# A change to a kernel

A Trainium2 kernel in Tile. Each change is traced through the code before it is run; then its result is given, and at the end why.

## The inputs

From the reference program:

~~~python
kernel_name = 'mk_sandwich_d2_jaxref_r8_b8f403'
~~~

The reference program's inputs, by name, type and shape:

~~~text
L0_attn_x: float32 [4, 1024, 128]
L0_attn_W_in: float32 [512, 128]
L0_attn_conv_w: float32 [256, 1, 3]
L0_attn_conv_b: float32 [256]
L0_attn_W_xproj: float32 [40, 256]
L0_attn_W_dt: float32 [256, 8]
L0_attn_b_dt: float32 [256]
L0_attn_A_log: float32 [256, 16]
L0_attn_D: float32 [256]
L0_attn_W_out: float32 [128, 256]
L0_ffn_gate_w: float32 [8, 128]
L0_ffn_W1: float32 [8, 128, 512]
L0_ffn_b1: float32 [8, 512]
L0_ffn_W2: float32 [8, 512, 128]
L0_ffn_b2: float32 [8, 128]
L0_ffn_sW1: float32 [128, 512]
L0_ffn_sb1: float32 [512]
L0_ffn_sW2: float32 [512, 128]
L0_ffn_sb2: float32 [128]
L1_attn_Wq: float32 [128, 512]
L1_attn_Wkv: float32 [128, 1024]
L1_attn_Wout: float32 [512, 128]
L1_attn_lambda_q1: float32 [32]
L1_attn_lambda_k1: float32 [32]
L1_attn_lambda_q2: float32 [32]
L1_attn_lambda_k2: float32 [32]
L1_attn_gamma: float32 [64]
L1_ffn_ln1_w: float32 [128]
L1_ffn_ln1_b: float32 [128]
L1_ffn_ln2_w: float32 [128]
L1_ffn_ln2_b: float32 [128]
L1_ffn_smha_sim: float32 [128, 8]
L1_ffn_smha_gates: float32 [8]
L1_ffn_q_proj: float32 [8, 128, 128]
L1_ffn_k_proj: float32 [8, 128, 128]
L1_ffn_v_proj: float32 [8, 128, 128]
L1_ffn_o_proj: float32 [8, 128, 128]
L1_ffn_moe_sim: float32 [128, 8]
L1_ffn_moe_gates: float32 [8]
L1_ffn_w1: float32 [8, 128, 128]
L1_ffn_w2: float32 [8, 128, 128]
~~~

## The kernel

This version passes the check below.

~~~python
import math
from contextlib import ExitStack
import concourse.bass as bass
import concourse.tile as tile
from concourse import mybir
from concourse._compat import with_exitstack
from concourse.masks import make_causal_mask, make_identity
F32 = mybir.dt.float32
AF = mybir.ActivationFunctionType
ALU = mybir.AluOpType
AX = mybir.AxisListType
PSUM = bass.MemoryType.PSUM
DRAM = bass.MemoryType.DRAM
P = 128
B, T, C = 4, 1024, 128
NB = T // P
HALF = 512
LN_EPS = 1e-5
NS, DTR, DE = 16, 8, 256
NPROJ = DTR + 2 * NS
E, FF = 8, 512
NK = FF // P
H, HD = 8, 32
LAMBDA_INIT = 0.8 - 0.6 * math.exp(-0.3 * 1)
RMS_EPS = 1e-8
LAG = 3
V_CW, V_CB, V_BDT, V_D, V_A = 0, 3, 4, 5, 6
NV = V_A + NS
def bc(ap, shape):
    return ap.unsqueeze(len(shape) - 1).to_broadcast(shape)
@with_exitstack
def model_kernel(ctx: ExitStack, tc: tile.TileContext, a: dict, out: bass.AP):
    nc = tc.nc
    const = ctx.enter_context(tc.tile_pool(name="const", bufs=1))
    small = ctx.enter_context(tc.tile_pool(name="small", bufs=3))
    x_d = a["x"].rearrange("b (n p) c -> b p n c", p=P)
    out_d = out.rearrange("b (n p) c -> b p n c", p=P)
    xs = [const.tile([P, NB, C], F32, name=f"x{b}") for b in range(B)]
    nc.sync.dma_start(xs[0], x_d[0])
    wa = tc.alloc_tile_pool(name="wa", bufs=1, side="right")
    def load(pool, name, shape, src, eng):
        t = pool.tile(shape, F32, name=name)
        eng.dma_start(t, src)
        return t
    vec = load(wa, "vec", [P, 2, NV], a["vec"].rearrange("(h p) v -> p h v", p=P), nc.scalar)
    w_in = load(wa, "w_in", [P, 2 * DE], a["w_in"], nc.scalar)
    w_x = load(wa, "w_x", [P, 2, NPROJ], a["w_x"].rearrange("(h p) r -> p h r", p=P), nc.scalar)
    w_dt = load(wa, "w_dt", [DTR, DE], a["w_dt"], nc.scalar)
    w_o = load(wa, "w_o", [P, 2, C], a["w_o"].rearrange("(h p) c -> p h c", p=P), nc.scalar)
    for b in range(1, B):
        nc.sync.dma_start(xs[b], x_d[b])
    gate_w = load(wa, "gate_w", [P, E], a["gate_w"], nc.sync)
    b1 = load(wa, "b1", [P, (E + 1) * NK], a["b1"], nc.sync)
    b2 = load(wa, "b2", [E + 1, C], a["b2"], nc.sync)
    w1 = wa.tile([P, E + 1, FF], F32, name="w1")
    w2 = wa.tile([P, E + 1, NK, C], F32, name="w2")
    nc.sync.dma_start(w1[:, 0:E, :], a["w1"].rearrange("e c f -> c e f"))
    nc.sync.dma_start(w1[:, E, :], a["sw1"])
    nc.sync.dma_start(w2[:, 0:E, :, :], a["w2"].rearrange("e (k p) c -> p e k c", p=P))
    nc.sync.dma_start(w2[:, E, :, :], a["sw2"].rearrange("(k p) c -> p k c", p=P))
    ident = const.tile([P, P], F32, name="ident")
    make_identity(nc, ident)
    eps = const.tile([P, 1], F32, name="eps")
    nc.vector.memset(eps, LN_EPS)
    before = const.tile([P, E, E], F32, name="before")
    nc.vector.memset(before, 0.0)
    for e in range(1, E):
        nc.vector.memset(before[:, e, 0:e], 1.0)
    sel = wa.tile([E + 1, E, P], F32, name="sel")
    nc.vector.tensor_copy(sel, bc(ident[0 : E + 1, 0:E], [E + 1, E, P]))
    def ln_stats(src, n):
        st = small.tile([P, NB, 6], F32, name="ln_st")
        mv = small.tile([P, NB, 2], F32, name="ln_mv")
        for i in range(n):
            nc.vector.bn_stats(st[:, i, :], src[:, i, :])
            nc.vector.bn_aggr(mv[:, i, :], st[:, i, :])
        sd = small.tile([P, NB], F32, name="ln_sd")
        nc.scalar.activation(sd[:, 0:n], mv[:, 0:n, 1], AF.Sqrt, bias=eps)
        rs = small.tile([P, NB], F32, name="ln_rs")
        nc.vector.reciprocal(rs[:, 0:n], sd[:, 0:n])
        return mv, rs
    def layernorm(dst, src, n):
        mv, rs = ln_stats(src, n)
        for i in range(n):
            nc.vector.tensor_scalar(
                dst[:, i, :], src[:, i, :], mv[:, i, 0:1], rs[:, i : i + 1], ALU.subtract, ALU.mult
            )
    def add_layernorm(dst, src, n, pool):
        y = pool.tile([P, n, C], F32, name="ln_y")
        layernorm(y, src, n)
        nc.vector.tensor_tensor(dst, dst, y, ALU.add)
    def transpose_blocks(dst, src, n, pool, tag):
        for g in range(0, n, 4):
            ps = pool.tile([P, HALF], F32, name="tr_ps", tag=tag)
            m = min(4, n - g)
            for i in range(m):
                nc.tensor.transpose(ps[:, i * P : (i + 1) * P], src[:, g + i, :], ident)
            nc.scalar.copy(dst[:, g * P : (g + m) * P], ps[:, 0 : m * P])
    def top2(dst, v, n, pool):
        shape = [P, n, E, E]
        other = v.unsqueeze(2).to_broadcast(shape)
        own = v.unsqueeze(3).to_broadcast(shape)
        gt = pool.tile(shape, F32, name="t2_gt")
        eq = pool.tile(shape, F32, name="t2_eq")
        nc.vector.tensor_tensor(gt, other, own, ALU.is_gt)
        nc.vector.tensor_tensor(eq, other, own, ALU.is_equal)
        nc.vector.tensor_tensor(eq, eq, before.unsqueeze(1).to_broadcast(shape), ALU.mult)
        nc.vector.tensor_tensor(gt, gt, eq, ALU.add)
        rank = pool.tile([P, n, E], F32, name="t2_rank")
        nc.vector.tensor_reduce(rank, gt, AX.X, ALU.add)
        nc.vector.tensor_single_scalar(dst, rank, 2.0, ALU.is_lt)
    def normalized(dst, w, n, pool):
        s = pool.tile([P, n], F32, name="nm_s")
        nc.vector.tensor_reduce(s, w, AX.X, ALU.add)
        r = pool.tile([P, n], F32, name="nm_r")
        nc.vector.reciprocal(r, s)
        nc.vector.tensor_tensor(dst, w, bc(r, [P, n, E]), ALU.mult)
    with ExitStack() as ph:
        p1 = ph.enter_context(tc.tile_pool(name="m1", bufs=1))
        p2 = ph.enter_context(tc.tile_pool(name="m2", bufs=2))
        ps = ph.enter_context(tc.tile_pool(name="m_ps", bufs=4, space=PSUM))
        ps_y = ph.enter_context(tc.tile_pool(name="m_psy", bufs=1, space=PSUM))
        dr = ph.enter_context(tc.tile_pool(name="m_dram", bufs=2, space=DRAM))
        neg_a = wa.tile([P, 2, NS], F32, name="neg_a")
        nc.scalar.activation(neg_a, vec[:, :, V_A : V_A + NS], AF.Exp)
        nc.vector.tensor_scalar_mul(neg_a, neg_a, -1.0)
        for b in range(B):
            xn = p1.tile([P, NB, C], F32, name="m_xn")
            layernorm(xn, xs[b], NB)
            xnT = p1.tile([P, T], F32, name="m_xnT")
            transpose_blocks(xnT, xn, NB, ps, "mps")
            u = p1.tile([P, 2, T + 2], F32, name="m_u")
            nc.gpsimd.memset(u[:, :, 0:1], 0.0)
            nc.gpsimd.memset(u[:, :, T + 1 : T + 2], 0.0)
            zs = p2.tile([P, 2, T], F32, name="m_zs")
            for j in range(4):
                for h in range(2):
                    cols = slice(h * HALF, (h + 1) * HALF)
                    pp = ps.tile([P, HALF], F32, name="m_pp", tag="mps")
                    nc.tensor.matmul(pp, w_in[:, j * P : (j + 1) * P], xnT[:, cols], start=True, stop=True)
                    if j < 2:
                        nc.vector.tensor_copy(u[:, j, 1 + h * HALF : 1 + (h + 1) * HALF], pp)
                    else:
                        nc.scalar.activation(zs[:, j - 2, cols], pp, AF.Silu)
            uc = p2.tile([P, 2, T], F32, name="m_uc")
            for j in range(2):
                cv = p2.tile([P, T], F32, name="m_cv", tag="m_tmp")
                nc.vector.tensor_scalar_mul(cv, u[:, j, 0:T], vec[:, j, V_CW : V_CW + 1])
                for k in range(1, 3):
                    nc.vector.scalar_tensor_tensor(
                        cv, u[:, j, k : k + T], vec[:, j, V_CW + k : V_CW + k + 1], cv, ALU.mult, ALU.add
                    )
                nc.scalar.activation(uc[:, j, :], cv, AF.Silu, bias=vec[:, j, V_CB : V_CB + 1])
            proj = p1.tile([NPROJ, T], F32, name="m_proj")
            for h in range(2):
                cols = slice(h * HALF, (h + 1) * HALF)
                pp = ps.tile([P, HALF], F32, name="m_pp", tag="mps")
                for j in range(2):
                    nc.tensor.matmul(pp[0:NPROJ, :], w_x[:, j, :], uc[:, j, cols], start=j == 0, stop=j == 1)
                nc.scalar.copy(proj[:, cols], pp[0:NPROJ, :])
            bc_d = dr.tile([NPROJ, T], F32, name="m_bcd")
            nc.sync.dma_start(bc_d, proj)
            delta = p2.tile([P, 2, T], F32, name="m_delta")
            du = p2.tile([P, 2, T], F32, name="m_du")
            for j in range(2):
                ex = p2.tile([P, T], F32, name="m_ex", tag="m_tmp")
                lg = p2.tile([P, T], F32, name="m_lg", tag="m_lg", bufs=1)
                bdt = vec[:, j, V_BDT : V_BDT + 1]
                for h in range(2):
                    cols = slice(h * HALF, (h + 1) * HALF)
                    pp = ps.tile([P, HALF], F32, name="m_pp", tag="mps")
                    nc.tensor.matmul(pp, w_dt[:, j * P : (j + 1) * P], proj[0:DTR, cols], start=True, stop=True)
                    nc.scalar.activation(ex[:, cols], pp, AF.Abs, bias=bdt)
                    nc.vector.tensor_scalar(delta[:, j, cols], pp, bdt, 0.0, ALU.add, ALU.max)
                nc.scalar.activation(ex, ex, AF.Exp, scale=-1.0)
                nc.scalar.activation(lg, ex, AF.Ln, bias=1.0)
                nc.vector.tensor_tensor(delta[:, j, :], delta[:, j, :], lg, ALU.add)
                nc.vector.tensor_scalar(lg, ex, 1.0, -1.0, ALU.add, ALU.add)
                nc.vector.tensor_tensor(ex, ex, lg, ALU.subtract)
                nc.vector.tensor_tensor(delta[:, j, :], delta[:, j, :], ex, ALU.add)
                nc.vector.tensor_tensor(du[:, j, :], delta[:, j, :], uc[:, j, :], ALU.mult)
            y_ps = [ps_y.tile([P, T], F32, name=f"m_y{j}") for j in range(2)]
            for n in range(NS):
                bt = p2.tile([P, T], F32, name="m_bt")
                nc.sync.dma_start(bt, bc_d[DTR + n, :].partition_broadcast(P))
                ct = p2.tile([P, T], F32, name="m_ct")
                nc.sync.dma_start(ct, bc_d[DTR + NS + n, :].partition_broadcast(P))
                for j in range(2):
                    da = p2.tile([P, T], F32, name="m_da")
                    nc.scalar.activation(da, delta[:, j, :], AF.Exp, scale=neg_a[:, j, n : n + 1])
                    hb = p2.tile([P, T], F32, name="m_hb")
                    nc.vector.tensor_tensor(hb, du[:, j, :], bt, ALU.mult)
                    hh = p2.tile([P, T], F32, name="m_hh")
                    nc.vector.tensor_tensor_scan(hh, da, hb, 0.0, ALU.mult, ALU.add)
                    nc.vector.tensor_tensor(hb, hh, ct, ALU.mult)
                    for h in range(2):
                        cols = slice(h * HALF, (h + 1) * HALF)
                        nc.tensor.matmul(y_ps[j][:, cols], ident, hb[:, cols], start=n == 0, stop=n == NS - 1)
            y = uc
            for j in range(2):
                nc.vector.scalar_tensor_tensor(
                    y[:, j, :], uc[:, j, :], vec[:, j, V_D : V_D + 1], y_ps[j], ALU.mult, ALU.add
                )
                nc.vector.tensor_tensor(y[:, j, :], y[:, j, :], zs[:, j, :], ALU.mult)
            for g in range(2):
                po = ps.tile([P, 4, C], F32, name="m_po", tag="mps")
                for i in range(4):
                    t0 = (g * 4 + i) * P
                    for j in range(2):
                        nc.tensor.matmul(po[:, i, :], y[:, j, t0 : t0 + P], w_o[:, j, :], start=j == 0, stop=j == 1)
                add_layernorm(xs[b][:, g * 4 : g * 4 + 4, :], po, 4, small)
    wb = ctx.enter_context(tc.tile_pool(name="wb", bufs=1, reuse_waits="tile"))
    w_q = load(wb, "w_q", [P, 2 * H * HD], a["w_q"], nc.sync)
    w_kv = load(wb, "w_kv", [P, 4 * H * HD], a["w_kv"], nc.sync)
    w_out = load(wb, "w_out", [P, 4, C], a["w_out"].rearrange("(k p) c -> p k c", p=P), nc.sync)
    lams = load(wb, "lams", [P, 4, HD], a["lams"].partition_broadcast(P).rearrange("p (k d) -> p k d", k=4), nc.sync)
    gam = load(wb, "gam", [P, 1], a["gam"].unsqueeze(1), nc.sync)
    lnw = load(wb, "lnw", [P, 4, C], a["lnw"].partition_broadcast(P).rearrange("p (k d) -> p k d", k=4), nc.sync)
    sims = load(wb, "sims", [P, 2 * E], a["sims"], nc.sync)
    gates = load(wb, "gates", [P, 2 * E], a["gates"].partition_broadcast(P), nc.sync)
    ew = {}
    for nm in ("q_proj", "k_proj", "v_proj", "o_proj", "e_w1", "e_w2"):
        ew[nm] = load(wb, nm, [P, E, P], a[nm].rearrange("e c h -> c e h"), nc.sync)
    def expert_bcast(combT, e, cols, pool, tag):
        k = combT.shape[0]
        bp = pool.tile([P, HALF], F32, name="eb_ps", tag=tag)
        nc.tensor.matmul(bp, sel[0:k, e, :], combT[:, cols], start=True, stop=True)
        return bp
    def comb_transpose(dst, src, k, pool, tag):
        for g in range(2):
            tp = pool.tile([P, HALF], F32, name="ct_ps", tag=tag)
            for i in range(4):
                nc.tensor.transpose(tp[0:k, i * P : (i + 1) * P], src[:, g * 4 + i, :], ident)
            nc.scalar.copy(dst[:, g * HALF : (g + 1) * HALF], tp[0:k, :])
    with ExitStack() as ph:
        p1 = ph.enter_context(tc.tile_pool(name="f1", bufs=1))
        p2 = ph.enter_context(tc.tile_pool(name="f2", bufs=2))
        p3 = ph.enter_context(tc.tile_pool(name="f3", bufs=3))
        ps_h = ph.enter_context(tc.tile_pool(name="f_psh", bufs=3, space=PSUM))
        ps_b = ph.enter_context(tc.tile_pool(name="f_psb", bufs=2, space=PSUM))
        ps_y = ph.enter_context(tc.tile_pool(name="f_psy", bufs=2, space=PSUM))
        ps_t = ph.enter_context(tc.tile_pool(name="f_pst", bufs=1, space=PSUM))
        for b in range(B):
            xn = p2.tile([P, NB, C], F32, name="f_xn")
            layernorm(xn, xs[b], NB)
            xnT = p2.tile([P, T], F32, name="f_xnT")
            transpose_blocks(xnT, xn, NB, ps_t, "fpt")
            lg = ps_t.tile([P, NB, E], F32, name="f_lg", tag="fpt")
            for i in range(NB):
                nc.tensor.matmul(lg[:, i, :], xnT[:, i * P : (i + 1) * P], gate_w, start=True, stop=True)
            mx = p1.tile([P, NB], F32, name="f_mx")
            nc.vector.tensor_reduce(mx, lg, AX.X, ALU.max)
            pr = p1.tile([P, NB, E], F32, name="f_pr")
            nc.vector.tensor_tensor(pr, lg, bc(mx, [P, NB, E]), ALU.subtract)
            nc.scalar.activation(pr, pr, AF.Exp)
            s2 = p1.tile([P, NB, E], F32, name="f_s2")
            top2(s2, pr, NB, p1)
            nc.vector.tensor_tensor(pr, pr, s2, ALU.mult)
            comb = p1.tile([P, NB, E + 1], F32, name="f_comb")
            nc.vector.memset(comb[:, :, E : E + 1], 1.0)
            normalized(comb[:, :, 0:E], pr, NB, p1)
            combT = p2.tile([E + 1, T], F32, name="f_combT")
            comb_transpose(combT, comb, E + 1, ps_t, "fpt")
            for h in range(2):
                cols = slice(h * HALF, (h + 1) * HALF)
                yp = ps_y.tile([P, HALF], F32, name="f_yp")
                nc.tensor.matmul(yp, b2, combT[:, cols], start=True, stop=False)
                def up(e):
                    ht = p3.tile([P, NK, HALF], F32, name="f_ht")
                    for k in range(NK):
                        hp = ps_h.tile([P, HALF], F32, name="f_hp")
                        nc.tensor.matmul(hp, w1[:, e, k * P : (k + 1) * P], xnT[:, cols], start=True, stop=True)
                        i = e * NK + k
                        nc.scalar.activation(ht[:, k, :], hp, AF.Gelu, bias=b1[:, i : i + 1])
                    if e < E:
                        bp = expert_bcast(combT, e, cols, ps_b, "fpb")
                        nc.vector.tensor_tensor(ht, ht, bp.unsqueeze(1).to_broadcast([P, NK, HALF]), ALU.mult)
                    return ht
                ht = up(0)
                for e in range(E + 1):
                    nxt = up(e + 1) if e < E else None
                    for k in range(NK):
                        nc.tensor.matmul(
                            yp, w2[:, e, k, :], ht[:, k, :], start=False, stop=e == E and k == NK - 1
                        )
                    ht = nxt
                yT = p2.tile([P, 4, P], F32, name="f_yT")
                nc.vector.tensor_copy(yT.rearrange("p a c -> p (a c)"), yp)
                tp = ps_t.tile([P, 4, C], F32, name="f_tp", tag="fpt")
                for i in range(4):
                    nc.tensor.transpose(tp[:, i, :], yT[:, i, :], ident)
                add_layernorm(xs[b][:, h * 4 : h * 4 + 4, :], tp, 4, small)
    wa.release()
    with ExitStack() as ph:
        p1 = ph.enter_context(tc.tile_pool(name="d1", bufs=1))
        p2 = ph.enter_context(tc.tile_pool(name="d2", bufs=2))
        dr = ph.enter_context(tc.tile_pool(name="d_dram", bufs=2, space=DRAM))
        ps_s = ph.enter_context(tc.tile_pool(name="d_pss", bufs=3, space=PSUM))
        ps_v = ph.enter_context(tc.tile_pool(name="d_psv", bufs=2, space=PSUM))
        lm = p1.tile([P, 2, HD], F32, name="d_lm")
        nc.vector.tensor_tensor(lm, lams[:, 0:4:2, :], lams[:, 1:4:2, :], ALU.mult)
        le = p1.tile([P, 2], F32, name="d_le")
        nc.vector.tensor_reduce(le, lm, AX.X, ALU.add)
        nc.scalar.activation(le, le, AF.Exp)
        nlam = p1.tile([P, 1], F32, name="d_nlam")
        nc.vector.tensor_tensor(nlam, le[:, 1:2], le[:, 0:1], ALU.subtract)
        nc.vector.tensor_scalar_add(nlam, nlam, -LAMBDA_INIT)
        for k in range(4):
            nc.vector.tensor_scalar(w_out[:, k, :], w_out[:, k, :], gam, 1.0 - LAMBDA_INIT, ALU.mult, ALU.mult)
        for b in range(B):
            xn = p1.tile([P, NB, C], F32, name="d_xn")
            layernorm(xn, xs[b], NB)
            xnT = p1.tile([P, T], F32, name="d_xnT")
            transpose_blocks(xnT, xn, NB, ps_v, "dpv")
            v = p1.tile([P, NB, 2 * H * HD], F32, name="d_v")
            for i in range(NB):
                pp = ps_v.tile([P, HALF], F32, name="d_pp", tag="dpv")
                nc.tensor.matmul(pp, xnT[:, i * P : (i + 1) * P], w_kv[:, 2 * H * HD :], start=True, stop=True)
                nc.scalar.copy(v[:, i, :], pp)
            oT = p1.tile([P, 4, T], F32, name="d_oT")
            ses = p1.tile([P, NB, H, 2], F32, name="d_ses", bufs=2)
            qk = {}
            def queries_keys(hp):
                for a in range(2):
                    q = p2.tile([P, T], F32, name="d_q", bufs=4)
                    k = p2.tile([P, HALF], F32, name="d_k", bufs=4)
                    qk[2 * hp + a] = q, k
                for w, sc, nm in ((w_q, HD**-0.5, "q"), (w_kv, 1.0, "k")):
                    st = p2.tile([P, T], F32, name=f"d_{nm}s", bufs=1)
                    for c in range(2):
                        cols = slice(c * HALF, (c + 1) * HALF)
                        pp = ps_v.tile([P, HALF], F32, name="d_pp", tag="dpv")
                        nc.tensor.matmul(pp, w[:, hp * P : (hp + 1) * P], xnT[:, cols], start=True, stop=True)
                        nc.vector.tensor_scalar_mul(st[:, cols], pp, sc)
                        if c == 0:
                            yield
                    fl = dr.tile([P, T], F32, name=f"d_{nm}f")
                    nc.sync.dma_start(fl, st)
                    for a in range(2):
                        q, k = qk[2 * hp + a]
                        for s in range(2):
                            src = slice((2 * a + s) * HD, (2 * a + s + 1) * HD)
                            for c in range(2):
                                g = slice((2 * s + c) * HD, (2 * s + c + 1) * HD)
                                if nm == "q":
                                    nc.sync.dma_start(q[g, :], fl[src, :])
                                else:
                                    nc.sync.dma_start(k[g, :], fl[src, c * HALF : (c + 1) * HALF])
                    yield
            class Unit:
                def __init__(self, h, qb, wT):
                    self.h, self.qb, self.wT = h, qb, wT
                    self.sp, self.pe = [], []
                    self.se = ses[:, qb, h, :]
                def products(self):
                    q, k = qk[self.h]
                    for s in range(2):
                        sp = ps_s.tile([P, T], F32, name="d_sp")
                        for c in range(2):
                            g = slice((2 * s + c) * HD, (2 * s + c + 1) * HD)
                            nc.tensor.matmul(
                                sp[:, c * HALF : (c + 1) * HALF],
                                q[g, self.qb * P : (self.qb + 1) * P],
                                k[g, :],
                                start=True,
                                stop=True,
                            )
                        self.sp.append(sp)
                def exponents(self, s):
                    m = small.tile([P, 1], F32, name="d_m", bufs=6)
                    nc.vector.tensor_reduce(m, self.sp[s], AX.X, ALU.max, negate=True)
                    pt = p2.tile([P, T], F32, name=f"d_pt{s}", tag=f"d_pt{s}", bufs=LAG + 2 - s)
                    nc.scalar.activation(pt, self.sp[s], AF.Exp, bias=m, accum_out=self.se[:, s : s + 1])
                    self.pe.append(pt)
                def factor(self):
                    self.cf = small.tile([P, 1], F32, name="d_cf", bufs=6)
                    nc.vector.reciprocal(self.cf, self.se[:, 1:2])
                    nc.vector.tensor_scalar(self.cf, self.cf, self.se[:, 0:1], nlam, ALU.mult, ALU.mult)
                def combined(self):
                    p, p_2 = self.pe
                    if self.h % 2 == 0:
                        nc.gpsimd.tensor_scalar_mul(p_2, p_2, self.cf)
                        nc.gpsimd.tensor_tensor(p, p, p_2, ALU.add)
                    else:
                        nc.vector.scalar_tensor_tensor(p, p_2, self.cf, p, ALU.mult, ALU.add)
                def turned(self):
                    a = self.h % 2
                    for c in range(2):
                        tp = ps_v.tile([P, 4, P], F32, name="d_tp", tag="dpv")
                        for i in range(4):
                            kb = c * 4 + i
                            nc.tensor.transpose(tp[:, i, :], self.pe[0][:, kb * P : (kb + 1) * P], ident)
                        dst = self.wT[:, c * 4 : c * 4 + 4, a, :]
                        if c == 1 and a == 0:
                            nc.vector.tensor_copy(dst, tp)
                        else:
                            nc.scalar.copy(dst, tp)
                def values(self):
                    hp = self.h // 2
                    if self.h % 2 == 0:
                        return
                    op = ps_v.tile([P, P], F32, name="d_op", tag="dpv")
                    for kb in range(NB):
                        for a in range(2):
                            h = 2 * hp + a
                            nc.tensor.matmul(
                                op[a * 64 : (a + 1) * 64, :],
                                v[:, kb, h * 64 : (h + 1) * 64],
                                self.wT[:, kb, a, :],
                                start=kb == 0,
                                stop=kb == NB - 1,
                            )
                    nc.vector.tensor_copy(oT[:, hp, self.qb * P : (self.qb + 1) * P], op)
            for _ in queries_keys(0):
                pass
            with tc.manual_schedule():
                units = []
                for hp in range(H // 2):
                    prep = queries_keys(hp + 1) if hp < H // 2 - 1 else iter(())
                    for qb in range(NB):
                        wT = p2.tile([P, NB, 2, P], F32, name="d_wT")
                        for a in range(2):
                            u = Unit(2 * hp + a, qb, wT)
                            units.append(u)
                            u.products()
                            u.exponents(0)
                            if len(units) > 1:
                                units[-2].factor()
                            u.exponents(1)
                            if len(units) > 1:
                                units[-2].combined()
                            if len(units) > LAG + 1:
                                units[-LAG - 2].values()
                            if len(units) > LAG:
                                units[-LAG - 1].turned()
                            next(prep, None)
                units[-1].factor()
                units[-1].combined()
                units[-LAG - 1].values()
                for u in units[-LAG:]:
                    u.turned()
                    u.values()
            r1 = p1.tile([P, NB, H], F32, name="d_r1")
            nc.vector.reciprocal(r1, ses[:, :, :, 0])
            at = p2.tile([P, NB, H, 2 * HD], F32, name="d_at", bufs=1)
            ss = p1.tile([P, NB, H], F32, name="d_ss")
            for i in range(NB):
                tp = ps_v.tile([P, H, 2 * HD], F32, name="d_tp2", tag="dpv")
                for j in range(4):
                    nc.tensor.transpose(tp[:, 2 * j : 2 * j + 2, :].rearrange("p a c -> p (a c)"), oT[:, j, i * P : (i + 1) * P], ident)
                nc.vector.tensor_tensor(at[:, i, :, :], tp, bc(r1[:, i, :], [P, H, 2 * HD]), ALU.mult)
                sq = p2.tile([P, H, 2 * HD], F32, name="d_sq", tag="d_pt1", bufs=LAG + 1)
                nc.scalar.activation(sq, at[:, i, :, :], AF.Square)
                nc.vector.tensor_reduce(ss[:, i, :], sq, AX.X, ALU.add)
            nc.scalar.activation(ss, ss, AF.Sqrt, scale=1.0 / (2 * HD))
            nc.vector.tensor_scalar_add(ss, ss, RMS_EPS)
            rn = p1.tile([P, NB, H], F32, name="d_rn")
            nc.vector.reciprocal(rn, ss)
            aT = oT
            for i in range(NB):
                nc.vector.tensor_tensor(at[:, i, :, :], at[:, i, :, :], bc(rn[:, i, :], [P, H, 2 * HD]), ALU.mult)
                tp = ps_v.tile([P, 4, P], F32, name="d_tp3", tag="dpv")
                for j in range(4):
                    nc.tensor.transpose(tp[:, j, :], at[:, i, 2 * j : 2 * j + 2, :].rearrange("p a c -> p (a c)"), ident)
                nc.scalar.copy(aT[:, :, i * P : (i + 1) * P], tp)
            for g in range(2):
                po = ps_v.tile([P, 4, C], F32, name="d_po", tag="dpv")
                for i in range(4):
                    t0 = (g * 4 + i) * P
                    for j in range(4):
                        nc.tensor.matmul(po[:, i, :], aT[:, j, t0 : t0 + P], w_out[:, j, :], start=j == 0, stop=j == 3)
                add_layernorm(xs[b][:, g * 4 : g * 4 + 4, :], po, 4, small)
    with ExitStack() as ph:
        p1 = ph.enter_context(tc.tile_pool(name="r1", bufs=1))
        p2 = ph.enter_context(tc.tile_pool(name="r2", bufs=2))
        ps = ph.enter_context(tc.tile_pool(name="r_ps", bufs=4, space=PSUM))
        ps_2 = ph.enter_context(tc.tile_pool(name="r_ps2", bufs=2, space=PSUM))
        causal = p1.tile([P, P], F32, name="causal")
        make_causal_mask(nc, causal, mask_val=-3.0e38)
        ones = p1.tile([P, P], F32, name="ones")
        nc.vector.memset(ones, 1.0)
        sq = p1.tile([P, 2 * E], F32, name="r_sq")
        nc.vector.tensor_tensor(sq, sims, sims, ALU.mult)
        cs = ps.tile([P, 2 * E], F32, name="r_cs", tag="rps")
        nc.tensor.matmul(cs, ones, sq, start=True, stop=True)
        nc.scalar.activation(sq, cs, AF.Sqrt)
        nc.vector.tensor_scalar_max(sq, sq, 1e-12)
        rq = p1.tile([P, 2 * E], F32, name="r_rq")
        nc.vector.reciprocal(rq, sq)
        simn = p1.tile([P, 2 * E], F32, name="r_simn")
        nc.vector.tensor_tensor(simn, sims, rq, ALU.mult)
        nc.scalar.activation(gates, gates, AF.Sigmoid)
        sel4 = p1.tile([P, E, P], F32, name="sel4")
        for g in range(4):
            rows = slice(g * 32, (g + 1) * 32)
            nc.vector.tensor_copy(sel4[rows, :, :], bc(ident[rows, g * 32 : g * 32 + E], [32, E, P]))
        def spread_rows(w, nm):
            wT = p1.tile([P, T], F32, name=nm)
            for g in range(2):
                tp = ps.tile([P, HALF], F32, name="r_tw", tag="rps")
                for i in range(4):
                    nc.tensor.transpose(tp[:, i * P : (i + 1) * P], w[:, g * 4 + i, :, :].rearrange("p a c -> p (a c)"), ident)
                nc.scalar.copy(wT[:, g * HALF : (g + 1) * HALF], tp)
            return wT
        def spread(wT, e, h):
            out = ps_2.tile([P, 2, HALF], F32, name="r_bp", tag="rps2")
            for j in range(2):
                g = (e % 4 + j) * 32
                nc.tensor.matmul(
                    out[:, j, :],
                    sel4[g : g + 32, e + j, :],
                    wT[g : g + 32, h * HALF : (h + 1) * HALF],
                    start=True,
                    stop=True,
                )
            return out
        def weighted(src, wT, h):
            t = p2.tile([P, E, HALF], F32, name="r_ws")
            for e in range(0, E, 2):
                bp = spread(wT, e, h)
                nc.vector.tensor_tensor(
                    t[:, e : e + 2, :], bp, src.unsqueeze(1).to_broadcast([P, 2, HALF]), ALU.mult
                )
            return t
        def affine(t, k):
            for o, op in ((0, ALU.mult), (1, ALU.add)):
                w = lnw[:, k + o, :].unsqueeze(1).to_broadcast([P, NB, C])
                nc.vector.tensor_tensor(t, t, w, op)
        def gating(rw, nT, n, k):
            sq = p1.tile([P, NB, C], F32, name="g_sq")
            nc.scalar.activation(sq, n, AF.Square)
            nn = p1.tile([P, NB], F32, name="g_nn")
            nc.vector.tensor_reduce(nn, sq, AX.X, ALU.add)
            nc.scalar.activation(nn, nn, AF.Sqrt)
            nc.vector.tensor_scalar_max(nn, nn, 1e-12)
            rn = p1.tile([P, NB], F32, name="g_rn")
            nc.vector.reciprocal(rn, nn)
            lp = ps.tile([P, NB, E], F32, name="g_lp", tag="rps")
            for i in range(NB):
                nc.tensor.matmul(lp[:, i, :], nT[:, i * P : (i + 1) * P], simn[:, k * E : (k + 1) * E], start=True, stop=True)
            l = p1.tile([P, NB, E], F32, name="g_l")
            nc.vector.tensor_tensor(l, lp, bc(rn, [P, NB, E]), ALU.mult)
            nc.vector.tensor_tensor(l, l, gates[:, k * E : (k + 1) * E].unsqueeze(1).to_broadcast([P, NB, E]), ALU.subtract)
            on = p1.tile([P, NB, E], F32, name="g_on")
            nc.vector.tensor_single_scalar(on, l, 0.0, ALU.is_gt)
            no = p1.tile([P, NB], F32, name="g_no")
            nc.vector.tensor_reduce(no, on, AX.X, ALU.max)
            nc.vector.tensor_single_scalar(no, no, 0.0, ALU.is_equal)
            t2 = p1.tile([P, NB, E], F32, name="g_t2")
            top2(t2, l, NB, p1)
            nc.vector.tensor_tensor(t2, t2, bc(no, [P, NB, E]), ALU.mult)
            nc.vector.tensor_tensor(on, on, t2, ALU.max)
            nc.vector.tensor_scalar_max(l, l, 0.0)
            nc.scalar.activation(l, l, AF.Exp)
            nc.vector.tensor_tensor(l, l, on, ALU.mult)
            normalized(l, l, NB, p1)
            nc.gpsimd.memset(rw, 0.0)
            nc.gpsimd.tensor_copy(rw[:, :, :, 0:E], l.unsqueeze(2).to_broadcast([P, NB, 4, E]))
        SC = P**-0.5
        for b in range(B):
            xin = p1.tile([P, NB, C], F32, name="r_xin", bufs=2)
            layernorm(xin, xs[b], NB)
            n1 = p1.tile([P, NB, C], F32, name="r_n", bufs=2)
            layernorm(n1, xin, NB)
            affine(n1, 0)
            nT = p1.tile([P, T], F32, name="r_nT", bufs=2)
            transpose_blocks(nT, n1, NB, ps, "rps")
            rw = p1.tile([P, NB, 4, 32], F32, name="r_rw")
            gating(rw, nT, n1, 0)
            wT = spread_rows(rw, "r_wT")
            qkv = {nm: p1.tile([P, T], F32, name=f"r_{nm}") for nm in ("q_proj", "k_proj", "v_proj")}
            for h in range(2):
                cols = slice(h * HALF, (h + 1) * HALF)
                ns = weighted(nT[:, cols], wT, h)
                for nm in ("q_proj", "k_proj", "v_proj"):
                    pp = ps.tile([P, HALF], F32, name="r_pp", tag="rps")
                    for e in range(E):
                        nc.tensor.matmul(pp, ew[nm][:, e, :], ns[:, e, :], start=e == 0, stop=e == E - 1)
                    nc.scalar.copy(qkv[nm][:, cols], pp)
            q, k = qkv["q_proj"], qkv["k_proj"]
            v = p1.tile([P, NB * P], F32, name="r_v", bufs=2)
            transpose_blocks(v, qkv["v_proj"].rearrange("p (n c) -> p n c", c=P), NB, ps, "rps")
            hs = p1.tile([P, NB, C], F32, name="r_hs", bufs=2)
            se = p1.tile([P, NB], F32, name="r_se")
            ri = p1.tile([P, NB], F32, name="r_ri")
            for h in range(2):
                pT = p1.tile([P, NB, 4, P], F32, name="r_pT")
                for qb in range(h * 4, h * 4 + 4):
                    nk = (qb + 1) * P
                    sp = ps_2.tile([P, T], F32, name="r_sp", tag="rps2")
                    for c in range(0, nk, HALF):
                        cols = slice(c, min(c + HALF, nk))
                        nc.tensor.matmul(sp[:, cols], q[:, qb * P : nk], k[:, cols], start=True, stop=True)
                    nc.vector.tensor_tensor(sp[:, qb * P : nk], sp[:, qb * P : nk], causal, ALU.add)
                    m = small.tile([P, 1], F32, name="r_m")
                    nc.vector.tensor_reduce(m, sp[:, 0:nk], AX.X, ALU.max)
                    nc.vector.tensor_scalar_mul(m, m, -SC)
                    pt = p2.tile([P, T], F32, name="r_pt")
                    nc.scalar.activation(pt[:, 0:nk], sp[:, 0:nk], AF.Exp, bias=m, scale=SC, accum_out=se[:, qb : qb + 1])
                    tp = ps_2.tile([P, NB, P], F32, name="r_tp", tag="rps2")
                    for kb in range(qb + 1):
                        nc.tensor.transpose(tp[:, kb, :], pt[:, kb * P : (kb + 1) * P], ident)
                    nc.scalar.copy(pT[:, 0 : qb + 1, qb - h * 4, :], tp[:, 0 : qb + 1, :])
                op = ps.tile([P, 4, P], F32, name="r_op", tag="rps")
                for kb in range(h * 4 + 4):
                    lo = max(0, kb - h * 4)
                    nc.tensor.matmul(
                        op[:, lo:, :], v[:, kb * P : (kb + 1) * P], pT[:, kb, lo:, :], start=kb == 0, stop=kb == h * 4 + 3
                    )
                oT = p1.tile([P, HALF], F32, name="r_oT")
                nc.scalar.copy(oT, op.rearrange("p a c -> p (a c)"))
                nc.vector.reciprocal(ri[:, h * 4 : h * 4 + 4], se[:, h * 4 : h * 4 + 4])
                as_ = weighted(oT, wT, h)
                for i in range(4):
                    po = ps.tile([P, C], F32, name="r_po", tag="rps")
                    for e in range(E):
                        nc.tensor.matmul(po, as_[:, e, i * P : (i + 1) * P], ew["o_proj"][:, e, :], start=e == 0, stop=e == E - 1)
                    n = h * 4 + i
                    nc.vector.scalar_tensor_tensor(hs[:, n, :], po, ri[:, n : n + 1], xin[:, n, :], ALU.mult, ALU.add)
            n2 = p1.tile([P, NB, C], F32, name="r_n", bufs=2)
            layernorm(n2, hs, NB)
            affine(n2, 2)
            nT = p1.tile([P, T], F32, name="r_nT", bufs=2)
            transpose_blocks(nT, n2, NB, ps, "rps")
            rw2 = p1.tile([P, NB, 4, 32], F32, name="r_rw")
            gating(rw2, nT, n2, 1)
            wT = spread_rows(rw2, "r_wT2")
            for h in range(2):
                cols = slice(h * HALF, (h + 1) * HALF)
                yp = ps.tile([P, HALF], F32, name="r_yp", tag="rps")
                def up(e):
                    it = p2.tile([P, 2, HALF], F32, name="r_it")
                    for j in range(2):
                        ip = ps.tile([P, HALF], F32, name="r_ip", tag="rps")
                        nc.tensor.matmul(ip, ew["e_w1"][:, e + j, :], nT[:, cols], start=True, stop=True)
                        nc.scalar.activation(it[:, j, :], ip, AF.Gelu)
                    nc.vector.tensor_tensor(it, it, spread(wT, e, h), ALU.mult)
                    return it
                it = up(0)
                for e in range(0, E, 2):
                    nxt = up(e + 2) if e < E - 2 else None
                    for j in range(2):
                        nc.tensor.matmul(yp, ew["e_w2"][:, e + j, :], it[:, j, :], start=e + j == 0, stop=e + j == E - 1)
                    it = nxt
                yT = p2.tile([P, 4, P], F32, name="r_yT")
                nc.vector.tensor_copy(yT.rearrange("p a c -> p (a c)"), yp)
                tp = ps.tile([P, 4, C], F32, name="r_tp2", tag="rps")
                for i in range(4):
                    nc.tensor.transpose(tp[:, i, :], yT[:, i, :], ident)
                blk = slice(h * 4, h * 4 + 4)
                nc.vector.tensor_tensor(hs[:, blk, :], hs[:, blk, :], tp, ALU.add)
                add_layernorm(xs[b][:, blk, :], hs[:, blk, :], 4, small)
                nc.sync.dma_start(out_d[b, :, blk, :], xs[b][:, blk, :])
def kernel(**inputs):
    import numpy as np
    import concourse.bacc as bacc
    from concourse.bass_utils import run_bass_kernel_spmd as run
    def L0(n):
        return np.asarray(inputs["L0_" + n])
    def L1(n):
        return np.asarray(inputs["L1_" + n])
    w_x = L0("attn_W_xproj")
    nb = 2 * NS
    arrays = {
        "x": L0("attn_x"),
        "w_in": L0("attn_W_in").T,
        "vec": np.concatenate(
            [
                L0("attn_conv_w")[:, 0, :],
                L0("attn_conv_b")[:, None],
                L0("attn_b_dt")[:, None],
                L0("attn_D")[:, None],
                L0("attn_A_log"),
            ],
            axis=1,
        ),
        "w_x": np.concatenate([w_x[nb:], w_x[:nb]], axis=0).T,
        "w_dt": L0("attn_W_dt").T,
        "w_o": L0("attn_W_out").T,
        "gate_w": L0("ffn_gate_w").T,
        "w1": L0("ffn_W1"),
        "sw1": L0("ffn_sW1"),
        "b1": np.concatenate([L0("ffn_b1"), L0("ffn_sb1")[None]], axis=0).reshape(-1, P).T,
        "w2": L0("ffn_W2"),
        "sw2": L0("ffn_sW2"),
        "b2": np.concatenate([L0("ffn_b2"), L0("ffn_sb2")[None]], axis=0),
        "w_q": L1("attn_Wq"),
        "w_kv": L1("attn_Wkv"),
        "w_out": L1("attn_Wout"),
        "lams": np.concatenate([L1("attn_lambda_" + n) for n in ("q1", "k1", "q2", "k2")]),
        "gam": np.concatenate([L1("attn_gamma")] * 2),
        "lnw": np.concatenate([L1("ffn_" + n) for n in ("ln1_w", "ln1_b", "ln2_w", "ln2_b")]),
        "sims": np.concatenate([L1("ffn_smha_sim"), L1("ffn_moe_sim")], axis=1),
        "gates": np.concatenate([L1("ffn_smha_gates"), L1("ffn_moe_gates")]),
        "q_proj": L1("ffn_q_proj"),
        "k_proj": L1("ffn_k_proj"),
        "v_proj": L1("ffn_v_proj"),
        "o_proj": L1("ffn_o_proj"),
        "e_w1": L1("ffn_w1"),
        "e_w2": L1("ffn_w2"),
    }
    arrays = {n: np.ascontiguousarray(v) for n, v in arrays.items()}
    nc = bacc.Bacc("TRN2", target_bir_lowering=False, num_devices=1)
    args = {
        n: nc.dram_tensor(f"in_{n}_dram", v.shape, mybir.dt.from_np(v.dtype), kind="ExternalInput").ap()
        for n, v in arrays.items()
    }
    res = nc.dram_tensor("out_dram", (B, T, C), F32, kind="ExternalOutput").ap()
    with tile.TileContext(nc) as tc:
        model_kernel(tc, args, res)
    r = run(nc, [{f"in_{n}_dram": v for n, v in arrays.items()}], core_ids=[0])
    return r.results[0]["out_dram"]
~~~

## The check

Each version is built for the chip and then run in the instruction-level simulator with its race detector on. The run must end, and the outputs must be finite and agree with the reference within bounds. A version can fail by a data race, a semaphore race, a deadlock, NaN or inf, wrong values, a read of memory that it has not written, or a refusal by the build. The simulator fills memory that was never written with NaN and refuses most reads of bytes that still belong to an earlier tile. Tile gives a tile its slot at its first write; tiles of one tag take their slots in the order in which the code first writes them, while other ready work may be reordered; a deadlock over slots is found when the kernel is built. The race detector takes semaphore waits and drains, with what follows from them, as order. Queue order serves between TensorE's matmuls and transposes, except in the row-tile case below; on another engine it does not order a compute instruction's write after an earlier compute instruction's read, whatever the distance. It also counts as data races, when nothing orders them, two engines on one PSUM bank and 32-partition quadrant, reads included; two matmuls from different row tiles of one tiling mode into one bank and quadrant; and two Pool instructions in which different Q7 cores both read or both write the same 16 partitions, the cores being counted from each operand's start partition. A wait on an engine's compute instruction covers its earlier compute instructions. Most reads of SBUF or PSUM bytes last written under another tensor's name are refused, padding included.

## Change 1, to the kernel above

~~~diff
--- before.py
+++ after.py
@@ -473,7 +473,8 @@
     with ExitStack() as ph:
         p1 = ph.enter_context(tc.tile_pool(name="r1", bufs=1))
         p2 = ph.enter_context(tc.tile_pool(name="r2", bufs=2))
-        ps = ph.enter_context(tc.tile_pool(name="r_ps", bufs=4, space=PSUM))
+        ps = ph.enter_context(tc.tile_pool(name="r_ps", bufs=3, space=PSUM))
+        ps_y = ph.enter_context(tc.tile_pool(name="r_psy", bufs=1, space=PSUM))
         ps_2 = ph.enter_context(tc.tile_pool(name="r_ps2", bufs=2, space=PSUM))
         causal = p1.tile([P, P], F32, name="causal")
         make_causal_mask(nc, causal, mask_val=-3.0e38)
@@ -495,7 +496,7 @@
             rows = slice(g * 32, (g + 1) * 32)
             nc.vector.tensor_copy(sel4[rows, :, :], bc(ident[rows, g * 32 : g * 32 + E], [32, E, P]))
         def spread_rows(w, nm):
-            wT = p1.tile([P, T], F32, name=nm)
+            wT = p1.tile([P, T], F32, name=nm, bufs=2)
             for g in range(2):
                 tp = ps.tile([P, HALF], F32, name="r_tw", tag="rps")
                 for i in range(4):
@@ -527,7 +528,7 @@
                 w = lnw[:, k + o, :].unsqueeze(1).to_broadcast([P, NB, C])
                 nc.vector.tensor_tensor(t, t, w, op)
         def gating(rw, nT, n, k):
-            sq = p1.tile([P, NB, C], F32, name="g_sq")
+            sq = p2.tile([P, NB, C], F32, name="g_sq", tag="r_pt")
             nc.scalar.activation(sq, n, AF.Square)
             nn = p1.tile([P, NB], F32, name="g_nn")
             nc.vector.tensor_reduce(nn, sq, AX.X, ALU.add)
@@ -557,30 +558,38 @@
             nc.gpsimd.memset(rw, 0.0)
             nc.gpsimd.tensor_copy(rw[:, :, :, 0:E], l.unsqueeze(2).to_broadcast([P, NB, 4, E]))
         SC = P**-0.5
-        for b in range(B):
+        def batch(b):
             xin = p1.tile([P, NB, C], F32, name="r_xin", bufs=2)
             layernorm(xin, xs[b], NB)
+            yield 6
             n1 = p1.tile([P, NB, C], F32, name="r_n", bufs=2)
             layernorm(n1, xin, NB)
             affine(n1, 0)
+            yield 6
             nT = p1.tile([P, T], F32, name="r_nT", bufs=2)
             transpose_blocks(nT, n1, NB, ps, "rps")
-            rw = p1.tile([P, NB, 4, 32], F32, name="r_rw")
+            rw = p2.tile([P, NB, 4, 32], F32, name="r_rw", tag="r_pt")
+            yield 3
             gating(rw, nT, n1, 0)
+            yield 8
             wT = spread_rows(rw, "r_wT")
-            qkv = {nm: p1.tile([P, T], F32, name=f"r_{nm}") for nm in ("q_proj", "k_proj", "v_proj")}
+            yield 3
+            qkv = {nm: p1.tile([P, T], F32, name=f"r_{nm}", bufs=1 if nm == "v_proj" else 2) for nm in ("q_proj", "k_proj", "v_proj")}
             for h in range(2):
                 cols = slice(h * HALF, (h + 1) * HALF)
                 ns = weighted(nT[:, cols], wT, h)
+                yield 3
                 for nm in ("q_proj", "k_proj", "v_proj"):
                     pp = ps.tile([P, HALF], F32, name="r_pp", tag="rps")
                     for e in range(E):
                         nc.tensor.matmul(pp, ew[nm][:, e, :], ns[:, e, :], start=e == 0, stop=e == E - 1)
                     nc.scalar.copy(qkv[nm][:, cols], pp)
+                    yield 7
             q, k = qkv["q_proj"], qkv["k_proj"]
             v = p1.tile([P, NB * P], F32, name="r_v", bufs=2)
             transpose_blocks(v, qkv["v_proj"].rearrange("p (n c) -> p n c", c=P), NB, ps, "rps")
-            hs = p1.tile([P, NB, C], F32, name="r_hs", bufs=2)
+            yield 2
+            hs = xin
             se = p1.tile([P, NB], F32, name="r_se")
             ri = p1.tile([P, NB], F32, name="r_ri")
             for h in range(2):
@@ -601,6 +610,7 @@
                     for kb in range(qb + 1):
                         nc.tensor.transpose(tp[:, kb, :], pt[:, kb * P : (kb + 1) * P], ident)
                     nc.scalar.copy(pT[:, 0 : qb + 1, qb - h * 4, :], tp[:, 0 : qb + 1, :])
+                    yield 3 + qb * 0.5
                 op = ps.tile([P, 4, P], F32, name="r_op", tag="rps")
                 for kb in range(h * 4 + 4):
                     lo = max(0, kb - h * 4)
@@ -610,24 +620,31 @@
                 oT = p1.tile([P, HALF], F32, name="r_oT")
                 nc.scalar.copy(oT, op.rearrange("p a c -> p (a c)"))
                 nc.vector.reciprocal(ri[:, h * 4 : h * 4 + 4], se[:, h * 4 : h * 4 + 4])
+                yield 5
                 as_ = weighted(oT, wT, h)
+                yield 3
                 for i in range(4):
                     po = ps.tile([P, C], F32, name="r_po", tag="rps")
                     for e in range(E):
                         nc.tensor.matmul(po, as_[:, e, i * P : (i + 1) * P], ew["o_proj"][:, e, :], start=e == 0, stop=e == E - 1)
                     n = h * 4 + i
                     nc.vector.scalar_tensor_tensor(hs[:, n, :], po, ri[:, n : n + 1], xin[:, n, :], ALU.mult, ALU.add)
+                    yield 2.5
             n2 = p1.tile([P, NB, C], F32, name="r_n", bufs=2)
             layernorm(n2, hs, NB)
             affine(n2, 2)
+            yield 6
             nT = p1.tile([P, T], F32, name="r_nT", bufs=2)
             transpose_blocks(nT, n2, NB, ps, "rps")
-            rw2 = p1.tile([P, NB, 4, 32], F32, name="r_rw")
+            rw2 = p2.tile([P, NB, 4, 32], F32, name="r_rw", tag="r_pt")
+            yield 3
             gating(rw2, nT, n2, 1)
+            yield 8
             wT = spread_rows(rw2, "r_wT2")
+            yield 3
             for h in range(2):
                 cols = slice(h * HALF, (h + 1) * HALF)
-                yp = ps.tile([P, HALF], F32, name="r_yp", tag="rps")
+                yp = ps_y.tile([P, HALF], F32, name="r_yp")
                 def up(e):
                     it = p2.tile([P, 2, HALF], F32, name="r_it")
                     for j in range(2):
@@ -642,7 +659,8 @@
                     for j in range(2):
                         nc.tensor.matmul(yp, ew["e_w2"][:, e + j, :], it[:, j, :], start=e + j == 0, stop=e + j == E - 1)
                     it = nxt
-                yT = p2.tile([P, 4, P], F32, name="r_yT")
+                    yield 4
+                yT = p1.tile([P, 4, P], F32, name="r_yT")
                 nc.vector.tensor_copy(yT.rearrange("p a c -> p (a c)"), yp)
                 tp = ps.tile([P, 4, C], F32, name="r_tp2", tag="rps")
                 for i in range(4):
@@ -651,6 +669,19 @@
                 nc.vector.tensor_tensor(hs[:, blk, :], hs[:, blk, :], tp, ALU.add)
                 add_layernorm(xs[b][:, blk, :], hs[:, blk, :], 4, small)
                 nc.sync.dma_start(out_d[b, :, blk, :], xs[b][:, blk, :])
+                yield 4
+        LEAD = 48
+        waiting = list(range(B))
+        streams = [[0.0, batch(waiting.pop(0))], [float(LEAD), batch(waiting.pop(0))]]
+        while streams:
+            st = min(streams, key=lambda x: x[0])
+            took = next(st[1], None)
+            if took is not None:
+                st[0] += took
+            elif waiting:
+                st[1] = batch(waiting.pop(0))
+            else:
+                streams.remove(st)
 def kernel(**inputs):
     import numpy as np
     import concourse.bacc as bacc
~~~

### Trace

1. The hunks, in order:
   - PSUM: `r_ps` goes from 4 to 3 buffers, and a new pool `r_psy` has 1.
   - `spread_rows`: `r_wT` and `r_wT2` get 2 buffers each.
   - `g_sq` moves to `p2` under tag `r_pt`.
   - The batch body becomes a generator with yields. `rw` and `rw2` move to tag `r_pt`, q and k get 2 buffers, `r_v_proj` stays at 1, and `hs = xin` replaces the `r_hs` tile.
   - Yields are added after each `qb`, after `oT`, after `as_` and after each `po`.
   - The second half gets yields, `yp` goes to `ps_y`, and `r_yT` goes to `p1` with 1 buffer.
   - The driver interleaves two streams with `LEAD = 48`.
   - `r_se`, `r_ri`, `r_pT` and `r_oT` are not edited and keep 1 buffer each.

2. PSUM space. `r_ps` uses 3 banks and `r_psy` 1. The `rps2` tiles are [P, 1024] F32, 4096 bytes or 2 banks, and two of them make 4. The total is 8 banks of 8, which fits.

3. SBUF space, per partition. Added: `r_wT` 4096, `r_wT2` 4096, q and k 8192. Removed: `g_sq` 4096, `r_rw` 4096, `r_hs` 8192, and `r_yT` from 4096 to 2048. The net is 16384 - 18432 = -2048 bytes. Every member of tag `r_pt` is 4096 bytes, so its slots do not grow. No space refusal follows.

4. Does `hs = xin` damage data? The write `hs[:, n, :]` takes `xin[:, n, :]` as its own third operand, element for element and at the same place. Nothing reads the original xin block after that. The instruction is single-rate VectorE work with a PSUM input, so the split halves of a 2-port mode do not arise. This closes by the matching indices.

5. The clock of one batch, in local time at which each segment starts:
   - 0 xin, 6 n1, 12 nT, 15 gating, 23 spread.
   - 26 weighted, 29/36/43 projections, 50 weighted, 53/60/67 projections, 74 v.
   - 76, 79, 82.5, 86.5 for qb 0 to 3, then 91 `oT`, 96 `as_`, 99 to 106.5 `po`.
   - 109, 114, 119.5, 125.5 for qb 4 to 7, then 132 `oT` and reciprocal, 137 `as_`, 140 to 147.5 `po`.
   - 150 n2, 156 nT, 159 gating, 167 spread, 170 to 206 MoE, 210 end.

   Stream 0 starts at 0 and stream 1 at 48. On a tie, `min` takes the first list entry, stream 0.

6. Do the two streams meet in the MoE part, where `yp` (1 slot) and `r_it` (2 slots) live across yields? Stream 0 is there at 170 to 210 and 380 to 420, stream 1 at 218 to 258 and 428 to 468. The windows are disjoint, so `r_psy` and `r_it` are safe.

7. `r_v_proj`, 1 slot: stream 0 first writes it at 43 and last reads it at 74. Stream 1 first writes it at 48 + 43 = 91, so there is no clash. `r_ws`, 2 slots: stream 1 holds one from 74 to 91. At 96 stream 0 writes `as_`, held until 106.5, and at 98 stream 1 takes the other. Stream 0 asks again at 137. This also closes.

8. `rw` under `r_pt` across `yield 8`: each stream can hold one slot, and its next segment is its own `spread_rows`, which reads and frees it. `g_sq` is dead once `nn` is reduced, before `rw` is first written by the memset. No cycle arises here alone.

9. `r_se`, 1 slot: is it live in both streams at once? In stream 0 it is first written by the activation of qb 0 at 76, and its last accesses are the activation of qb 7 at 125.5 and `nc.vector.reciprocal(ri[:, h * 4 : h * 4 + 4], se[:, h * 4 : h * 4 + 4])` at 132. Stream 1 reaches its qb 0 at 48 + 76 = 124. The code order around there is stream 0 qb 6 (119.5), stream 1 v (122), stream 1 qb 0 (124), stream 0 qb 7 (125.5), stream 1 qb 1 (127). The live ranges overlap.

10. Would overlap only delay stream 1? Stream 1's first write of `se` is `nc.scalar.activation(pt[:, 0:nk], ..., accum_out=se[:, qb : qb + 1])`, which is also the first write of its `pt`, tag `r_pt`. It needs the sole `se` slot, which stream 0 frees only after its qb 7 activation and the reciprocal at 132. Stream 0's qb 7 activation is itself the first write of a later `r_pt` tile. Tiles of one tag are first written in code order, so stream 0's `pt` of qb 7 must follow stream 1's `pt` of qb 0. Each activation therefore waits for the other. Two `r_pt` slots do not help, because the block is the order within the tag.

11. A second cycle does not depend on `r_pt`. `r_pT` has 1 slot. Stream 0's second pT is live from 109 until its `op` matmuls at 132, and stream 1's pT is first written by `nc.scalar.copy(pT...)` in the segment at 124. Until that copy runs, stream 1's `tp` stays in a slot of `rps2`. In tag order, stream 1's `sp` and `tp` of qb 0 come before stream 0's `sp` and `tp` of qb 7. With stream 1's `tp` held, its `sp` unable to be exponentiated without `se`, and only two slots, stream 0's `tp` of qb 7 cannot come before the blocked one.

12. Can reordering of ready work escape? Stream 0's qb 7 exponent is needed to release `se`, and its `pt` comes later in its tag. Nothing ready breaks that edge, and no `bufs` in the diff gives `se` a second slot. In the old loop a batch finished all its `se` reads before the next batch's first `pt`, so the order agreed with the releases.

13. Weighing: space, aliasing, MoE windows and projections close. The `se` against `r_pt` cycle follows from the fixed yield sums and does not depend on timing in the machine. It is met while the slots are assigned in the build, before any value could be judged. The forecast is a deadlock over slots, found when the kernel is built.

Verdict before the run: it deadlocks (chance of passing: 4 in 100).

### Result

The version deadlocked.

~~~text
DeadlockException: Deadlock detected!
Tile r_se_17101 (needed by I-17111, InstActivation from kernel.py::608) is waiting for a slot of tag 'r_se' (without tag= or offset=, a tile's tag is its name) of pool 'r1' (bufs=1); all of that tag's slots are held by r_se_16841.
If the tiles on a line above must be live at the same time, raise bufs= for their tag or give some of them another tag.
  line 740, in kernel: with tile.TileContext(nc) as tc:
~~~

## Trying a fix

Steps 9 and 10 found it: r_se_17101 waits while r_se_16841 holds the only r_se slot, since LEAD = 48 is shorter than the live range 76 to 132. r_ri (91 to 147.5) needs over 56.5. A longer lead also separates r_pT, whose second slot costs 16384 bytes.

~~~diff
--- before.py
+++ after.py
@@ -671,5 +671,5 @@
                 nc.sync.dma_start(out_d[b, :, blk, :], xs[b][:, blk, :])
                 yield 4
-        LEAD = 48
+        LEAD = 60
         waiting = list(range(B))
         streams = [[0.0, batch(waiting.pop(0))], [float(LEAD), batch(waiting.pop(0))]]
~~~

Stream 1 now first writes r_se and r_pT at 136, after 132, r_oT at 151, after 137, and r_ri at 151, after 147.5. Stream 0's next attention begins at 286, after 207.5. The MoE windows become 170 to 210 and 230 to 270, and r_v_proj's stay apart. Tags with two slots hold at most one tile per stream across yields. Space is unchanged. The remaining risk is a fault in the shared r_pt slots or in hs = xin that the deadlock hid. Chance of passing: 88 in 100.

The patched version passed the check.

The run confirms that `LEAD = 60` lets the build assign all slots and that the values pass; the patched version was not run on a chip. It cures the fault for the check. It gives up 12 units of overlap in the yield clock and keeps both streams. A second `r_se` slot was another place to start, but `r_pT` would still overlap and might need mending too. The try asks slightly too much of the lead for `r_ri`: exactly 56.5 would also keep its ranges apart, since a tie goes to stream 0. No other hunk was tested alone.

## Why change 1 failed

The deciding rule comes from the check text: tiles of one tag are first written in code order. The yields fix that order, so it can require a later write before the release on which an earlier one waits. Before the change, the plain `for b in range(B)` loop placed every `se` read of a batch ahead of the next batch's first `se` write.

On a chip. The build stops while the instructions are being ordered, so no program exists and nothing reaches a chip.

The trace in hindsight. Steps 9 and 10 decided it; 76, 124, 125.5 and 132 recount correctly.

Step 11 is right that a second cycle does not depend on `r_pt`: in `rps2`, stream 1's unwritten `tp` precedes stream 0's qb 7 `sp` in code order, which closes a cycle through `r_se`. It is false in "With stream 1's `tp` held", and so in the part it gives `r_pT`. While the activation that needs `se` is blocked, stream 1's `tp` is never written, so it holds no slot.

The `r_pT` ranges do overlap (124 against 132). With `se` available, however, stream 1's `tp` could hold one `rps2` slot while stream 0's `sp` and then `tp` used the other, letting stream 0 reach its `op` matmuls, which use `rps`. `r_pT` alone is not shown to deadlock, and this was not run. The patched version lacks that overlap: 136 against 132.

The first result settles the doubt in step 12 about reordering. The pass of the patched version shows no deadlock in the other tags at a lead of 60; it says nothing of them at 48.

To carry over. When batches are interleaved by yield costs, sum the costs for every tag whose tiles live across yields, and count how many of its tiles are live at once. If a first write comes in code order before the last use of the tile whose slot it needs, check whether the releasing work must first write a tile of some tag that comes after one which the blocked work, or work that depends on it, has yet to write.
